# A change to a kernel

A Trainium2 kernel in raw Bass. Each change is traced through the code before it is run; then its result is given, and at the end why.

## The inputs

The reference program's inputs, by name, type and shape:

~~~text
x: float32 [8, 512, 256]
ctx_1024: float32 [8, 512, 256]
mask_1x1xSxS2_bk0: bool [1, 1, 512, 512]
L0_attn_Wq_down: float32 [256, 1024]
L0_attn_Wk_down: float32 [256, 1024]
L0_attn_Wv_down: float32 [256, 1024]
L0_attn_Wq_up_c: float32 [64, 8]
L0_attn_Wq_up_e: float32 [64, 8]
L0_attn_Wk_up_c: float32 [64, 8]
L0_attn_Wk_up_e: float32 [64, 8]
L0_attn_Wv_up: float32 [64, 16]
L0_attn_Wc: float32 [256, 256]
L0_xattn_w_q: float32 [256, 256]
L0_xattn_b_q: float32 [256]
L0_xattn_w_k: float32 [256, 256]
L0_xattn_b_k: float32 [256]
L0_xattn_w_v: float32 [256, 256]
L0_xattn_b_v: float32 [256]
L0_xattn_w_o: float32 [256, 256]
L0_xattn_b_o: float32 [256]
L0_ffn_router_w: float32 [256, 8]
L0_ffn_router_b: float32 [8]
L0_ffn_w1: float32 [8, 256, 1024]
L0_ffn_b1: float32 [8, 1024]
L0_ffn_w2: float32 [8, 1024, 256]
L0_ffn_b2: float32 [8, 256]
~~~

## The kernel

This version passes the check below. Parts that the changes do not touch are left out, as marked.

~~~python
import concourse.bass as bass
from concourse import mybir
from contextlib import ExitStack
F32 = mybir.dt.float32
F32R = mybir.dt.float32r
BF16 = mybir.dt.bfloat16
I32 = mybir.dt.int32
U8 = mybir.dt.uint8
ALU = mybir.AluOpType
ACT = mybir.ActivationFunctionType
AX = mybir.AxisListType
P = 128
B, S, C = 8, 512, 256
H, DH = 16, 16
LAT = 64
TT = S // P
KT = C // P
GROUPS, GH = 4, 4
PAIRS = H // 2
TURNS = 2 * B
NG = TURNS * GROUPS
SPAN = 16 * GROUPS
# ... lines 23 to 28 left out
BIG = float(2 ** 30)
EPS = 1e-5
E_N, DFF, CAP = 8, 1024, 512
NT = B * TT
# ... lines 33 to 36 left out
M_KINDS = ("xt", "qk", "v", "mt", "og", "ot", "y", "xt3", "lg", "bo")
def is_cross(t):
    return t >= B
def turned_by_vector(s):
    return s[0] == "qk" and s[1] == 0 and s[3] == 1
def pooled(s):
    return s[0] == "qk" and (not is_cross(s[1]) or s[2] == 0) and not turned_by_vector(s)
# ... lines 44 to 50 stand in the diff
    at = {}
    def put(u, *step):
        at.setdefault(u, []).append(step)
    for g in range(NG):
        for kt in range(TT):
# ... lines 56 to 60 left out
    for g in range(NG):
# ... lines 62 to 64 left out
        put(16 * g - 7, "shift", g)
        if not is_cross(g // GROUPS):
            for kt in range(TT):
                put(16 * g + 4 * kt + 5, "tri", g, kt)
        put(16 * (g + 1) + 15, "og", g)
# ... lines 70 to 82 stand in the diff
            put(far + (65, 66, 75, 76)[i], "stack", t, i // 2, i % 2)
        put(near + 11, "v", t, 0)
        put(near + 15, "v", t, 1)
        put(own + 50, "resload", t)
        put(after + 3, "ot", t, 0)
# ... lines 88 to 91 left out
        if is_cross(t):
            put(far + (40 if t == B else 20), "split", t)
            put(far - SPAN + 46 if t > B else far + 30, "cload", t)
            put(own + 58, "bias", t)
            put(after + 33, "ln3", t)
            put(after + 45, "table", t)
            put(after + 47, "xt3", t, 0)
            put(after + 51, "xt3", t, 1)
# ... lines 100 to 111 left out
    for u in list(at):
        for s in at[u]:
            if s[0] in M_KINDS and second_reader(s):
                put(u + (0 if s[0] == "xt" and s[1] < 2 else 2), "rest", *s)
    return [s for u in sorted(at) for s in sorted(at[u], key=lambda s: ORDER.get(s[0], len(ORDER)))]
def ordinals(steps, of):
    place = {}
    for s in steps:
        if of(s):
            place[s] = len(place)
    return place
STEPS = program()
M = ordinals(STEPS, lambda s: s[0] in M_KINDS)
BY_M = sorted(M, key=M.get)
HI = ordinals(STEPS, high_first)
FREED = ordinals([s[1:] if s[0] == "rest" else s for s in STEPS if not (s[0] in M_KINDS and second_reader(s))],
                 lambda s: s[0] in M_KINDS and not by_scalar(s))
PO = ordinals(STEPS, pooled)
def attention(nc, x_in, x1, x_out, table, dram, ident, identb, logits):
    ctx = ExitStack()
    with ctx:
        def sb(n, shape, dt):
            return ctx.enter_context(nc.sbuf_tensor(n, shape, dt))
        def sem(n):
            return ctx.enter_context(nc.semaphore(n))
# ... lines 137 to 140 left out
        xin = sb("xin", [P, TT, C], F32)
        xres = sb("xres", [P, TT, C], F32)
        xn = sb("xn", [P, TT, C], F32)
        stats = sb("stats", [P, 2, TT, 6], F32)
        mv = sb("mv", [P, 2, TT, 2], F32)
        lnw = sb("lnw", [P, 2, 4, TT], F32)
# ... lines 147 to 216 left out
        pool_prep = sem("pool_prep")
# ... lines 218 to 227 left out
        pool_chain = sem("pool_chain")
        dve_chain = sem("dve_chain")
        xn_ready = sem("xn_ready")
# ... lines 231 to 234 left out
        m_ready = sem("m_ready")
# ... lines 236 to 246 left out
        pv_done = sem("pv_done")
# ... lines 248 to 277 left out
        def _(sp):
            def xload(t):
                if t > 0:
                    sp.wait_ge(xn_ready, t)
                if is_cross(t):
                    sp.wait_ge(stored, 16 * (t - B + 1))
                sp.dma_start(xin[:, :, :], x_v[t // B][t % B]).then_inc(x_loaded, 16)
# ... lines 285 to 301 left out
            for s in STEPS:
# ... lines 303 to 305 left out
                elif kind == "stack":
                    t, side, r = s[1:]
                    qk = ("qk", t, side, r)
# ... lines 309 to 316 left out
                    elif pooled(qk):
                        sp.wait_ge(q_pool, PO[qk] + 1)
# ... lines 319 to 348 left out
                elif kind == "table":
                    t = s[1]
                    sp.wait_ge(xn3_ready, t - B + 1)
                    sp.dma_start(x_v[3][t - B][:, :, 0:C], xn[:, :, :]).then_inc(rows_stored, 16)
# ... lines 353 to 373 left out
                elif kind == "key":
# ... lines 375 to 377 left out
                    for r in range(2):
                        row = 64 * r + KEY_ROW
                        sp.dma_start(kst[row:row + 1, buf, :, :].bitcast(F32),
                                     key_dram.unsqueeze(1).to_broadcast([1, PAIRS, S])).then_inc(key_row, 16)
# ... lines 382 to 384 left out
        def _(pool):
# ... lines 386 to 389 left out
            nc.gpsimd.memset(tri[:, :], 0.0).then_inc(pool_prep, 1)
            pool.wait_ge(pool_prep, 1)
            nc.gpsimd.affine_select(out=tri[:, S - P:S], in_=tri[:, S - P:S], compare_op=ALU.is_ge, fill=-BIG, base=0,
                                    pattern=[[-1, P]], channel_multiplier=1).then_inc(pool_prep, 1)
            chain = [0]
            def link(ins):
                chain[0] += 1
                ins.then_inc(pool_chain, 1)
                pool.wait_ge(pool_chain, chain[0])
            def deviation(i):
                v, y, a = (lnw[:, i, k, :] for k in range(3))
                link(nc.gpsimd.tensor_scalar(out=v, in0=mv[:, i, :, 1], scalar1=1.0, scalar2=EPS, op0=ALU.mult, op1=ALU.add))
                link(nc.gpsimd.tensor_tensor(out=y, in0=v, in1=half_neg[:, :], op=ALU.pow))
                link(nc.gpsimd.tensor_tensor(out=a, in0=y, in1=y, op=ALU.mult))
                link(nc.gpsimd.tensor_tensor(out=a, in0=a, in1=v, op=ALU.mult))
                link(nc.gpsimd.tensor_scalar(out=a, in0=a, scalar1=-0.5, scalar2=1.5, op0=ALU.mult, op1=ALU.add))
                link(nc.gpsimd.tensor_tensor(out=y, in0=y, in1=a, op=ALU.mult))
            def normalize(x, i, done):
                for t in range(TT):
                    last = nc.gpsimd.tensor_scalar(out=xn[:, t, :], in0=x[:, t, :], scalar1=mv[:, i, t, 0:1],
                                                   scalar2=lnw[:, i, 1, t:t + 1], op0=ALU.subtract, op1=ALU.mult)
                last.then_inc(done, 1)
            def split(hi, lo, src, done):
                link(nc.gpsimd.tensor_scalar(out=hi, in0=src, scalar1=1.0, scalar2=0.0, op0=ALU.mult, op1=ALU.add))
                nc.gpsimd.tensor_tensor(out=lo, in0=src, in1=hi.bitcast(F32), op=ALU.subtract).then_inc(done, 1)
            def run(steps):
                for s in steps:
                    kind = s[0]
# ... lines 418 to 424 stand in the diff
                        if t - 4 >= B:
                            pool.wait_ge(m_ready, M[("xt3", t - 4, 1)] + 1)
                            pool.wait_ge(rows_stored, 16 * (t - 4 - B + 1))
                        normalize(xin, 0, xn_ready)
                    elif kind == "ln3":
# ... lines 430 to 432 left out
                        pool.wait_ge(m_ready, M[("xt", ahead, 1)] + 1)
                        if t > B:
                            pool.wait_ge(m_ready, M[("xt3", t - 1, 1)] + 1)
# ... lines 436 to 441 left out
                    elif kind == "rotate" and pooled(("qk",) + s[1:]):
                        s = ("qk",) + s[1:]
                        t, side, r = s[1:]
                        if is_cross(t):
                            pool.wait_ge(h_done, HI[s] + 1)
                            link(nc.gpsimd.tensor_tensor(out=rope[:, r, :], in0=rope[:, r, :], in1=some_key[:, :], op=ALU.mult))
                        else:
                            evicted(pool, s)
                            src, turn = (rope_of(s)[:, i, :] for i in range(2))
                            link(nc.gpsimd.tensor_tensor(out=turn, in0=turn, in1=sinb, op=ALU.mult))
                            link(nc.gpsimd.tensor_tensor(out=src, in0=src, in1=turn, op=ALU.add))
                    elif kind == "split_qk" and pooled(("qk",) + s[1:]):
# ... lines 454 to 456 left out
                        src = rope[:, r, :] if is_cross(t) else rope_of(("qk",) + s[1:])[:, 0, :]
                        split(qk_h[:, side, r, :], qk_l[:, side, r, :], src, q_pool)
                    elif kind == "tri":
# ... lines 460 to 462 left out
                        nc.gpsimd.affine_select(out=own, in_=own, compare_op=ALU.is_ge, fill=0.0, base=0,
                                                pattern=[[0, GH], [1, P]], channel_multiplier=-1).then_inc(tri_done, 1)
                    elif kind == "split":
                        t = s[1]
                        pool.wait_ge(c_loaded, 16 * (t - B + 1))
                        if t > B:
                            pool.wait_ge(m_ready, M[("v", t - 1, 1)] + 1)
                        split(ct_h[:, :, :], ct_l[:, :, :], craw[:, :, :], ct_split)
                    elif kind == "wsplit":
                        i = s[1]
                        used = (("qk", B - 1, 1, 1), ("v", B - 1, 1), ("y", B - 1, 1))[i]
                        pool.wait_ge(w_raw, (32, 48, 64)[i])
                        pool.wait_ge(m_ready, M[used] + 1)
                        if i == 0:
                            for side in range(2):
                                link(nc.gpsimd.tensor_scalar(out=wqk[:, 0, side, :, :], in0=craw[:, side, :].rearrange("p (a c) -> p a c", a=KT),
                                                             scalar1=1.0, scalar2=0.0, op0=ALU.mult, op1=ALU.add))
                                last = nc.gpsimd.tensor_tensor(out=wqk[:, 1, side, :, :], in0=craw[:, side, :].rearrange("p (a c) -> p a c", a=KT),
                                                               in1=wqk[:, 0, side, :, :].bitcast(F32), op=ALU.subtract)
# ... lines 482 to 495 left out
            nc.gpsimd.memset(vals[:, :, :, :].rearrange("p a b c -> p (a b c)"), 1.0).then_inc(pool_prep, 1)
# ... lines 497 to 500 left out
        def _(pe):
# ... lines 502 to 528 left out
            def run(steps, masked):
                for s in steps:
# ... lines 531 to 535 left out
                    if kind == "pv":
# ... lines 537 to 552 left out
                        if kt == TT - 1 and j == GH - 1:
                            last.then_inc(pv_done, 1)
# ... lines 555 to 595 left out
                    elif kind in ("xt", "xt3"):
                        t, k = s[1:]
                        if kind == "xt":
                            pe.wait_ge(xn_ready, t + 1)
# ... lines 600 to 604 left out
                        for tt in range(TT):
                            if kind == "xt3" and t == TURNS - 1 and k == 0:
                                if tt < TT - 1:
                                    pe.wait_ge(xn3_last, tt + 1)
# ... lines 609 to 631 left out
                    elif kind == "v":
# ... lines 633 to 638 left out
                        for i in range(2):
                            tt = 2 * s[2] + i
# ... lines 641 to 661 left out
                    elif kind == "y":
# ... lines 663 to 668 left out
                        for i in range(2):
                            tt = 2 * s[2] + i
                            last = three(bank[:, i * C:(i + 1) * C], lambda p, k: wo[:, p, k, :], slice(0, C),
                                         ot_h, ot_l, slice(tt * P, (tt + 1) * P), True)
                    if kind in M_KINDS:
                        last.then_inc(m_ready, 1)
# ... lines 675 to 700 left out
            with pe.If(varies == 0):
                run(STEPS[turn:], False)
            with pe.If(varies != 0):
                for s in STEPS[turn:]:
                    run([s], s[0] in ("st", "p1") and is_cross(s[1] // GROUPS))
        @block.scalar
        def _(act):
            def clear(buf):
                for rows, value, done in ((kst, zero, kst_zero), (qst, unit, qst_ones)):
                    for half in range(2):
                        nc.scalar.activation(rows[:, buf, 4 * half:4 * half + 4, :], value[:, :].unsqueeze(2).to_broadcast([P, 4, S]),
# ... lines 712 to 727 left out
            first = STEPS.index(("xt", 0, 1)) + 1
            scores = STEPS.index(("st", 0, 0, 0))
            def step(s):
                kind = s[0]
                if kind == "st":
# ... lines 733 to 735 left out
                    nc.scalar.activation(probs[:, kt, j, 0:n], ps_st[:, i % 2, 0:n], ACT.Exp,
                                         scale=float(DH) ** -0.5).then_inc(exp_done, 1)
                elif kind == "pv" and s[2:] == (TT - 1, GH - 1):
                    g = s[1]
                    act.wait_ge(pv_done, g + 1)
                    if g > 0:
                        act.wait_ge(m_ready, M[("og", g - 1)] + 1)
                    nc.scalar.activation(oraw[:, :], ps_o[:, :], ACT.Copy).then_inc(o_raw, 1)
                elif high_first(s):
                    bank = m_bank(s)
                    act.wait_ge(m_ready, M[s] + 1)
                    if kind == "xt":
# ... lines 748 to 750 left out
                    elif kind == "xt3":
                        t, k = s[1:]
                        if t > B:
                            act.wait_ge(m_ready, M[("lg", t - 1, 1)] + 1)
                        elif k == 0:
                            act.wait_ge(m_ready, M[("bo",)] + 1)
                            act.wait_ge(w_ready, 3)
# ... lines 758 to 764 stand in the diff
                        last.then_inc(h_done, 1)
                    elif kind == "qk" and s[2] == 0:
                        t, side, r = s[1:]
                        act.wait_ge(q_pool, PO[s] - 1)
                        nc.scalar.activation(rope[:, r, :], bank, ACT.Identity, bias=bqk[:, side, r:r + 1]).then_inc(h_done, 1)
                    else:
                        t, side, r = s[1:]
                        act.wait_ge(stacked, 16 * STACK_DMAS * t)
                        nc.scalar.activation(qk_h[:, side, r, :], bank, ACT.Identity, bias=bqk[:, side, r:r + 1]).then_inc(h_done, 1)
            for s in STEPS[:first]:
# ... lines 775 to 780 left out
            for s in STEPS[first:scores]:
# ... lines 782 to 786 left out
            for k in range(KT):
                last = nc.scalar.activation(bv_wide[:, k, :], half_neg[:, 0:1].to_broadcast([P, P]), ACT.Identity, bias=bv[:, k:k + 1], scale=0.0)
            last.then_inc(bv_spread, 1)
            for s in STEPS[scores:]:
                step(s)
        @block.vector
        def _(dve):
            chain = [0]
            def link(ins):
                chain[0] += 1
                ins.then_inc(dve_chain, 1)
                dve.wait_ge(dve_chain, chain[0])
# ... lines 799 to 804 left out
            def run(steps):
                for s in steps:
                    kind = s[0]
                    if kind in ("ln", "ln3"):
                        t = s[1]
                        i = 0 if kind == "ln" else 1
                        src, done = ((xin, stats_ready), (xres, stats3_ready))[i]
                        if kind == "ln":
                            dve.wait_ge(x_loaded, 16 * (t + 1))
                            if t > 0:
                                dve.wait_ge(xn_ready, t)
# ... lines 816 to 819 left out
                        for tt in range(TT):
                            last = nc.vector.bn_stats(stats[:, i, tt, :], src[:, tt, :])
                        link(last)
                        for tt in range(TT):
                            last = nc.vector.bn_aggr(mv[:, i, tt, :], stats[:, i, tt, :])
                        last.then_inc(done, 1)
                        if kind == "ln3" and t == TURNS - 1:
                            dve.wait_ge(last_deviation, 1)
                            for tt in range(TT):
                                nc.vector.tensor_scalar(out=xn[:, tt, :], in0=xres[:, tt, :], scalar1=mv[:, 1, tt, 0:1],
                                                        scalar2=lnw[:, 1, 1, tt:tt + 1], op0=ALU.subtract, op1=ALU.mult
                                                        ).then_inc(xn3_last if tt < TT - 1 else xn3_ready, 1)
                    elif kind == "p1":
# ... lines 833 to 837 left out
                        if i == 0:
                            dve.wait_ge(pool_prep, 3)
                        if n == 0 and g >= 2:
                            dve.wait_ge(m_ready, M[("mt", g - 2)] + 1)
                        bank = ps_p1[:, i % 3, 0:keys]
                        if is_cross(g // GROUPS):
                            nc.vector.tensor_reduce(mx[:, g % 2, at:at + 1], bank, AX.X, ALU.max).then_inc(max_done, 1)
                        else:
# ... lines 846 to 851 stand in the diff
                    elif kind not in M_KINDS or high_first(s):
                        continue
                    bank = m_bank(s)
                    dve.wait_ge(m_ready, M[s] + 1)
                    if high_first(s):
                        dve.wait_ge(h_done, HI[s] + 1)
                    if kind in ("xt", "ot"):
                        hi, lo = (xt_h, xt_l) if kind == "xt" else (ot_h, ot_l)
                        nc.vector.tensor_tensor(out=lo[:, s[2], :], in0=bank, in1=hi[:, s[2], :].bitcast(F32),
                                                op=ALU.subtract).then_inc(m_free, 1)
                    elif kind == "qk":
                        t, side, r = s[1:]
                        if turned_by_vector(s):
# ... lines 865 to 868 left out
                            nc.vector.tensor_tensor(out=a, in0=bank, in1=cosb, op=ALU.mult)
# ... lines 870 to 872 left out
                            link(nc.vector.tensor_tensor(out=b, in0=b, in1=sinb, op=ALU.mult))
                            link(nc.vector.tensor_tensor(out=a, in0=a, in1=b, op=ALU.add))
                            link(nc.vector.tensor_copy(qk_h[:, side, r, :], a))
                            nc.vector.tensor_tensor(out=qk_l[:, side, r, :], in0=a, in1=qk_h[:, side, r, :].bitcast(F32),
                                                    op=ALU.subtract).then_inc(q_vector, 1)
                            dve.wait_ge(q_vector, side + 1)
                        elif not is_cross(t):
# ... lines 880 to 884 left out
                            nc.vector.tensor_tensor(out=a, in0=bank, in1=cosb, op=ALU.mult)
                            nc.vector.stream_shuffle(b, bank, [i ^ 8 for i in range(32)]).then_inc(m_free, 1)
                        else:
                            nc.vector.scalar_tensor_tensor(out=qk_l[:, side, r, :], in0=bank, scalar=bqk[:, side, r:r + 1],
                                                           in1=qk_h[:, side, r, :].bitcast(F32), op0=ALU.add,
# ... lines 890 to 897 stand in the diff
                            out = vals[:, t % 2, 2 * s[2] + i, 0:H * VW].rearrange("p (h e) -> p h e", e=VW)[:, :, 0:DH]
                            src = bank[:, i * C:(i + 1) * C].rearrange("p (h d) -> p h d", h=H)
                            last = nc.vector.tensor_copy(out, src)
                        last.then_inc(m_free, 1)
                    elif kind == "bo":
                        nc.vector.tensor_tensor(out=bo[:, :], in0=bank[:, 0:C], in1=bo[:, :], op=ALU.add).then_inc(m_free, 1)
                    elif kind == "lg":
                        at = (s[1] - B) * TT + 2 * s[2]
                        nc.vector.tensor_tensor(out=logits[:, at:at + 2, :], in0=bank[:, 0:2 * E_N].rearrange("p (t e) -> p t e", e=E_N),
                                                in1=rb[:, :].unsqueeze(1).to_broadcast([P, 2, E_N]), op=ALU.add).then_inc(m_free, 1)
                    elif kind == "mt":
                        if s[1] > 0:
                            dve.wait_ge(shifted, 32 * s[1])
                        nc.vector.tensor_scalar(out=shift[:, :], in0=bank[0:16, 0:P], scalar1=-1.0, scalar2=None,
                                                op0=ALU.mult).then_inc(m_free, 1)
                    elif kind == "og":
# ... lines 914 to 918 left out
                        nc.vector.tensor_tensor(
                            out=ocomp[:, :, (g % GROUPS) * GH * DH:(g % GROUPS + 1) * GH * DH].rearrange("p q (j d) -> p q j d", d=DH),
                            in0=bank.rearrange("p (q j d) -> p q j d", q=TT, d=32)[:, :, :, 0:DH],
                            in1=rec[:, g % 2, :].rearrange("p (q j) -> p q j", q=TT).unsqueeze(3).to_broadcast([P, TT, GH, DH]),
                            op=ALU.mult).then_inc(m_free, 1)
                    elif kind == "y":
                        t = s[1]
                        if is_cross(t):
                            dve.wait_ge(res_bias, t - B + 1)
                        else:
                            dve.wait_ge(xres_loaded, 16 * (t + 1))
# ... lines 930 to 936 stand in the diff
                    last = nc.vector.tensor_tensor(out=head_order(wqk[:, 1, i, ct, :]), in0=head_from(turned[i][:, ct * C:(ct + 1) * C]),
                                                   in1=head_order(wqk[:, 0, i, ct, :]).bitcast(F32), op=ALU.subtract)
                last.then_inc(prep_lo, 1)
            first = STEPS.index(("ln", 0)) + 1
            second = STEPS.index(("rest", "xt", 0, 1)) + 1
            third = STEPS.index(("qk", 0, 1, 1)) + 1
            fourth = STEPS.index(("rest", "xt", 1, 1)) + 1
            nc.vector.memset(ones, 1.0)
            run(STEPS[:first])
            dve.wait_ge(mask_loaded, 16)
            mask_link(nc.vector.tensor_scalar(out=mask_ones, in0=mask_u8, scalar1=1.0, scalar2=None, op0=ALU.mult))
            mask_link(nc.vector.tensor_scalar(out=lower_t[:, :, :], in0=mask_u8, scalar1=BIG, scalar2=-BIG, op0=ALU.mult, op1=ALU.add))
# ... lines 949 to 952 left out
            mask_link(nc.vector.tensor_tensor(out=differs, in0=keepers, in1=keep_all, op=ALU.subtract), False)
            dve.wait_ge(mask_mm, 2)
            mask_link(nc.vector.tensor_reduce(vary_sum, ps_m[:, 1, 0:TT], AX.X, ALU.add))
            nc.vector.tensor_scalar(out=vary[0:1, 0:1], in0=vary_sum[0:1, 0:1], scalar1=0.0, scalar2=None, op0=ALU.is_gt)
            mask_link(nc.vector.tensor_scalar(out=alike, in0=vary_sum, scalar1=0.0, scalar2=None, op0=ALU.is_equal))
            mask_link(nc.vector.tensor_tensor(out=key_cols, in0=keepers.unsqueeze(2).to_broadcast([P, TT, P]),
                                              in1=alike.unsqueeze(2).to_broadcast([P, TT, P]), op=ALU.mult), False)
            low_qk(0)
            low_qk(1)
            run(STEPS[first:second])
# ... lines 963 to 972 stand in the diff
            dve.wait_ge(mask_mm, 3)
            mask_link(nc.vector.tensor_copy(key_mask, ps_o[0:1, :]), False)
            run(STEPS[fourth:])
def mixture(nc, out, table, logits, dram, ident, identb):
    ctx = ExitStack()
    with ctx:
        def sb(n, shape, dt):
            return ctx.enter_context(nc.sbuf_tensor(f"moe_{n}", shape, dt))
        def sem(n):
            return ctx.enter_context(nc.semaphore(f"moe_{n}"))
# ... lines 983 to 997 stand in the diff
        begins = sb("begins", [P, 2, 2], F32)
        need = sb("need", [P, 1], F32)
        up_above = sb("up_above", [P, 2, P], F32)
        up_tied = sb("up_tied", [P, 2, P], F32)
        picked = sb("picked", [P, 2, P], F32)
        rank = sb("rank", [P, 2, P], F32)
        place = sb("place", [P, E_N, NT], I32)
        place_hi = sb("place_hi", [P, E_N, NT], I32)
        place_lo = sb("place_lo", [P, E_N, NT], I32)
        one = sb("one", [P, P], F32)
        before = sb("before", [P, P], BF16)
        own_row = sb("own_row", [P, E_N], BF16)
        same = sb("same", [P, P], BF16)
# ... lines 1011 to 1013 left out
        iota = sb("iota", [P, HI], I32)
        tile_no = sb("tile_no", [P, NT], I32)
        part_no = sb("part_no", [P, 1], F32)
        part_i = sb("part_i", [P, 1], I32)
        hot_hi = sb("hot_hi", [P, 2, NT, HI], BF16)
        hot_lo = sb("hot_lo", [P, 2, NT, LO], BF16)
        hot_id = sb("hot_id", [P, 2, NT, 2, LO], BF16)
# ... lines 1021 to 1023 left out
        ids = sb("ids", [P, E_N, CT], I32)
# ... lines 1025 to 1031 left out
        tok_h = sb("tok_h", [P, 2, KT, CAP], F32R)
        tok_l = sb("tok_l", [P, 2, KT, CAP], F32R)
        relu = sb("relu", [P, 2, CAP], F32)
        hid_h = sb("hid_h", [P, 4, CAP], F32R)
        hid_l = sb("hid_l", [P, 4, CAP], F32R)
# ... lines 1037 to 1039 left out
        ps_h = ctx.enter_context(nc.psum_tensor("moe_ps_h", [P, 2, S], F32))
        ps_y = ctx.enter_context(nc.psum_tensor("moe_ps_y", [P, CT, S], F32))
        in_loaded = sem("in_loaded")
        consts = sem("consts")
        pool_chain = sem("pool_chain")
        dve_chain = sem("dve_chain")
        scores_stored = sem("scores_stored")
        scored = sem("scored")
# ... lines 1048 to 1053 stand in the diff
        begins_ready = sem("begins_ready")
        rank_ready = sem("rank_ready")
        place_turned = sem("place_turned")
        hot_ready = sem("hot_ready")
        id_sum = sem("id_sum")
# ... lines 1059 to 1079 left out
        def hid(buf, e, ft):
            if e == E_N - 1 and ft >= 4:
                term = 0 if buf is hid_h else 1
                return w1[:, (e + 1) % 2, term, (ft - 4) // 2, (ft - 4) % 2 * CAP:((ft - 4) % 2 + 1) * CAP]
# ... lines 1084 to 1086 left out
        def _(sp):
# ... lines 1088 to 1099 left out
            with nc.allow_non_contiguous_dma(reason="8 scores of a row"):
# ... lines 1101 to 1105 left out
        def _(pool):
            n = 0
            for op in (
# ... lines 1109 to 1112 left out
                lambda: nc.gpsimd.iota(iota[:, :], pattern=[[1, HI]], base=0, channel_multiplier=0),
                lambda: nc.gpsimd.iota(tile_no[:, :], pattern=[[1, NT]], base=0, channel_multiplier=0),
                lambda: nc.gpsimd.iota(part_i[:, :], pattern=[[1, 1]], base=0, channel_multiplier=1),
# ... lines 1116 to 1119 left out
            ):
                n += 1
                op().then_inc(pool_chain, 1)
                pool.wait_ge(pool_chain, n)
            pool.sem_inc(consts, 1)
# ... lines 1125 to 1134 left out
            def scatter(e):
                if e > 0:
                    pool.wait_ge(scattered, 16 * CT * e)
                for c in range(CT):
                    pool.wait_ge(weighted, CT * e + (c + 1))
                    nc.gpsimd.indirect_dma_start(out=out[:, :], out_offset=bass.IndirectOffsetOnAxis(ap=ids[:, e, c:c + 1], axis=0),
                                                 in_=part[:, e % 2, c, :], in_offset=None, compute_op=ALU.add).then_inc(scattered, 16)
# ... lines 1142 to 1147 left out
                    gather(e + 2)
                scatter(e)
        @block.tensor
        def _(pe):
            pe.wait_ge(scored, 1)
# ... lines 1153 to 1161 stand in the diff
                nc.tensor.matmul(ps_h[:, 1, 2 * k + 1:2 * k + 2], same[:, :], sums[:, k, 0:1], start=False, stop=(k == 1))
            for h in range(2):
                last = nc.tensor.matmul(ps_h[:, 0, 0:1], same[:, :], sums[:, 0, h:h + 1], start=(h == 0), stop=(h == 1))
            last.then_inc(begins_ready, 1)
            pe.wait_ge(rank_ready, 1)
# ... lines 1167 to 1169 left out
            pe.wait_ge(consts, 1)
            def list_ids(e):
# ... lines 1172 to 1177 left out
                for t in range(NT):
                    last = nc.tensor.matmul(ps_a[0:HI, 0, 0:2 * LO], hot_hi[:, q, t, :], hot_id[:, q, t, :, :].rearrange("p a b -> p (a b)"),
                                            start=(t == 0), stop=(t == NT - 1))
# ... lines 1181 to 1201 left out
            def hidden(e, ft):
# ... lines 1203 to 1207 left out
                for k in range(KT):
                    if ft == 0:
                        pe.wait_ge(t_free, KT * e + k + 1)
                    for wp, xp in ((0, tok_h), (0, tok_l), (1, tok_h)):
                        last = nc.tensor.matmul(ps_h[:, i % 2, :], w1[:, q, wp, k, ft * P:(ft + 1) * P], xp[:, q, k, :],
# ... lines 1213 to 1239 left out
            def keep_busy(n):
                for _ in range(n):
                    nc.tensor.matmul(ps_y[:, CT - 1, :], same[:, :], above[:, :, :].rearrange("p h k -> p (h k)").bitcast(BF16),
# ... lines 1243 to 1266 left out
            pe.wait_ge(w_low, 4 * E_N)
            for ft in range(FT):
                hidden(E_N - 1, ft)
            last_results()
        @block.scalar
# ... lines 1272 to 1277 stand in the diff
                    act.wait_ge(w_loaded[q], 32 * (e // 2 + 1))
                    if e >= 2:
                        act.wait_ge(y_ready, FT * (e - 1))
                if part < 2:
# ... lines 1282 to 1293 left out
            for e in range(E_N):
                for ft in range(FT):
# ... lines 1296 to 1299 left out
                    nc.scalar.activation(relu[:, i % 2, :], ps_h[:, i % 2, :], ACT.Relu, bias=b1[:, e, ft:ft + 1]).then_inc(relu_done, 1)
                    if i >= 4:
                        act.wait_ge(y_ready, min(i - 3, (E_N - 1) * FT))
                    nc.scalar.activation(hid(hid_h, e, ft), ps_h[:, i % 2, :], ACT.Relu, bias=b1[:, e, ft:ft + 1]).then_inc(hid_high, 1)
# ... lines 1304 to 1308 left out
        def _(dve):
            n = [0]
            def link(ins):
                n[0] += 1
                ins.then_inc(dve_chain, 1)
                dve.wait_ge(dve_chain, n[0])
            link(nc.vector.tensor_reduce(top[:, :], logits[:, :, :], AX.X, ALU.max))
            nc.vector.tensor_tensor(out=logits[:, :, :], in0=logits[:, :, :], in1=top[:, :].unsqueeze(2).to_broadcast([P, NT, E_N]),
# ... lines 1317 to 1343 stand in the diff
                        last = nc.vector.tensor_scalar(out=flags[:, h, :], in0=score[:, h, :], scalar1=limit, scalar2=0.0,
                                                       op0=op, op1=ALU.add, accum_out=sums[:, i, h:h + 1])
            dve.wait_ge(consts, 1)
            link(last)
            link(nc.vector.tensor_tensor(out=same_before[:, :], in0=same[:, :], in1=before[:, :], op=ALU.mult))
# ... lines 1349 to 1351 left out
            nc.vector.tensor_scalar(out=need[:, :], in0=ps_h[:, 0, 0:1], scalar1=-1.0, scalar2=float(CAP), op0=ALU.mult, op1=ALU.add)
            link(nc.vector.tensor_copy(begins[:, :, :], ps_h[:, 1, 0:4].rearrange("p (k h) -> p k h", k=2)))
            for i, (up, flags) in enumerate(((up_tied, tied), (up_above, above))):
                for h in range(2):
                    last = nc.vector.tensor_tensor_scan(out=up[:, h, :], data0=one[:, :], data1=flags[:, h, :],
                                                        initial=begins[:, 1 - i, h:h + 1], op0=ALU.mult, op1=ALU.add)
            link(last)
            link(nc.vector.scalar_tensor_tensor(out=picked[:, :, :], in0=up_tied[:, :, :], scalar=need[:, 0:1], in1=tied[:, :, :],
                                                op0=ALU.is_le, op1=ALU.mult))
            nc.vector.scalar_tensor_tensor(out=rank[:, :, :], in0=up_tied[:, :, :], scalar=need[:, 0:1], in1=up_above[:, :, :],
                                           op0=ALU.min, op1=ALU.add)
            link(nc.vector.tensor_tensor(out=picked[:, :, :], in0=picked[:, :, :], in1=above[:, :, :], op=ALU.add))
            nc.vector.tensor_tensor(out=rank[:, :, :], in0=rank[:, :, :], in1=picked[:, :, :], op=ALU.mult).then_inc(rank_ready, 1)
            dve.wait_ge(place_turned, 1)
            def places(some):
                link(nc.vector.tensor_scalar(out=place[:, some, :], in0=ps_a[:, 1, 0:2 * P].rearrange("p (t e) -> p e t", e=E_N)[:, some, :],
                                             scalar1=-1.0, scalar2=None, op0=ALU.add))
                link(nc.vector.tensor_scalar(out=place_hi[:, some, :], in0=place[:, some, :], scalar1=4, scalar2=None, op0=ALU.arith_shift_right))
                link(nc.vector.tensor_scalar(out=place_lo[:, some, :], in0=place[:, some, :], scalar1=LO - 1, scalar2=None, op0=ALU.bitwise_and))
            places(slice(0, 1))
            def one_hots(e):
# ... lines 1373 to 1375 left out
                hi, lo = (v[:, e, :].unsqueeze(2) for v in (place_hi, place_lo))
                nc.vector.tensor_tensor(out=hot_hi[:, q, :, :], in0=hi.to_broadcast([P, NT, HI]),
                                        in1=iota[:, :].unsqueeze(1).to_broadcast([P, NT, HI]), op=ALU.is_equal)
                link(nc.vector.tensor_tensor(out=hot_lo[:, q, :, :], in0=lo.to_broadcast([P, NT, LO]),
                                             in1=iota[:, 0:LO].unsqueeze(1).to_broadcast([P, NT, LO]), op=ALU.is_equal))
                nc.vector.tensor_tensor(out=hot_id[:, q, :, 0, :], in0=hot_lo[:, q, :, :],
                                        in1=tile_no[:, :].unsqueeze(2).to_broadcast([P, NT, LO]), op=ALU.mult)
                nc.vector.tensor_scalar(out=hot_id[:, q, :, 1, :], in0=hot_lo[:, q, :, :], scalar1=part_no[:, 0:1], scalar2=None,
                                        op0=ALU.mult).then_inc(hot_ready, 1)
            def take_ids(e):
# ... lines 1386 to 1388 left out
                nc.vector.scalar_tensor_tensor(out=id_tok[:, q, :], in0=ps_a[0:HI, 0, 0:LO], scalar=float(P), in1=id_part[:, q, :],
                                               op0=ALU.mult, op1=ALU.add).then_inc(id_ready, 1)
            def column_ids(e):
                q = e % 2
                dve.wait_ge(id_spread, e + 1)
                link(nc.vector.tensor_tensor(out=id_wide[:, q, :].rearrange("p (j c) -> p j c", j=4),
                                             in0=ps_a[:, 0, 64:64 + LO].rearrange("p (j c) -> p j c", j=4),
                                             in1=quarter[:, :].unsqueeze(2).to_broadcast([P, 4, 4]), op=ALU.mult))
                with nc.allow_low_precision("one of four is not zero"):
                    nc.vector.tensor_reduce(ids[:, e, :], id_wide[:, q, :].rearrange("p (j c) -> p c j", j=4), AX.X,
                                            ALU.add).then_inc(ids_ready, 1)
            def low_w(e, part):
# ... lines 1401 to 1407 left out
                nc.vector.tensor_tensor(out=out_, in0=raw, in1=hi.bitcast(F32), op=ALU.subtract).then_inc(w_low, 1)
            def low_tokens(e, k):
# ... lines 1410 to 1412 left out
                nc.vector.tensor_tensor(out=tok_l[:, e % 2, k, :], in0=ps_a[:, k, :], in1=tok_h[:, e % 2, k, :].bitcast(F32),
                                        op=ALU.subtract).then_inc(t_free, 1)
# ... lines 1415 to 1438 left out
            for e in range(E_N):
                for ft in range(FT):
# ... lines 1441 to 1443 left out
                    nc.vector.tensor_tensor(out=hid(hid_l, e, ft), in0=relu[:, i % 2, :], in1=hid(hid_h, e, ft).bitcast(F32),
                                            op=ALU.subtract).then_inc(hid_low, 1)
# ... lines 1446 to 1463 left out
                for c in range(CT):
# ... lines 1465 to 1468 left out
                    nc.vector.scalar_tensor_tensor(out=part[:, e % 2, c, :], in0=ps_y[:, c, 0:C], scalar=own[:, e % 2, c:c + 1],
                                                   in1=part[:, e % 2, c, :], op0=ALU.mult, op1=ALU.add).then_inc(weighted, 1)
def layout(inputs):
# ... lines 1472 to 1497 left out
    sign = np.where(np.arange(dim) % 2 == 0, -1.0, 1.0).astype(np.float32)[:, None]
# ... lines 1499 to 1535 left out
~~~

## The check

Each version is built for the chip and then run in the instruction-level simulator with its race detector on. The run must end, and the outputs must be finite and agree with the reference within bounds. A version can fail by a data race, a semaphore race, a deadlock, NaN or inf, wrong values, a read of memory that it has not written, or a refusal by the build. The simulator fills memory that was never written with NaN and refuses most reads of bytes that still belong to an earlier tile.

## Change 1, to the kernel above

~~~diff
--- before.py
+++ after.py
@@ -44,7 +44,7 @@
 def high_first(s):
     return s[0] in ("xt", "ot") or (s[0] == "qk" and is_cross(s[1]) and s[2] == 1) or by_scalar(s)
 def by_scalar(s):
-    return s[0] == "xt3" or (s[0] in ("qk", "v") and is_cross(s[1]) and (s[0] == "v" or s[2] == 0))
+    return s[0] == "xt3" or (s[0] == "v" and (is_cross(s[1]) or s[1] == 0)) or (s[0] == "qk" and is_cross(s[1]) and s[2] == 0)
 def second_reader(s):
     return high_first(s) and not by_scalar(s)
 def program():
@@ -70,13 +70,13 @@
     for t in range(TURNS):
         far, near, own, after = (SPAN * (t + i) for i in (-2, -1, 0, 1))
         put(far - SPAN + 14, "xload", t)
-        put(far - 4 if t == 1 else far + 10, "ln", t)
-        put(far - 4 if t == 1 else far + 13, "norm", t)
-        put(far - 4 if t == 1 else far + 15, "scale", t)
+        put(far - 30 if t == 1 else far + 10, "ln", t)
+        put(far - 28 if t == 1 else far + 13, "norm", t)
+        put(far - 12 if t == 1 else far + 15, "scale", t)
         put(far + (17 if t == 1 else 23), "xt", t, 0)
         put(far + (18 if t == 1 else 27), "xt", t, 1)
         for i in range(4):
-            at_qk = far + ((19, 36, 43, 50) if t == 1 else (35, 43, 51, 59))[i]
+            at_qk = far + ((19, 20, 43, 50) if t == 1 else (35, 43, 51, 59))[i]
             put(at_qk, "qk", t, i // 2, i % 2)
             put(at_qk + 2, "rotate", t, i // 2, i % 2)
             put(at_qk + 4, "split_qk", t, i // 2, i % 2)
@@ -418,7 +418,7 @@
                     if kind == "norm":
                         pool.wait_ge(stats_ready, s[1] + 1)
                         deviation(0)
-                    elif kind == "scale":
+                    elif kind == "scale" and s[1] != 1:
                         t = s[1]
                         if t > 0:
                             pool.wait_ge(m_ready, M[("xt", t - 1, 1)] + 1)
@@ -758,7 +758,10 @@
                         nc.scalar.activation(xnt[:, k, :], bank, ACT.Copy).then_inc(h_done, 1)
                     elif kind == "v":
                         t = s[1]
-                        act.wait_ge(pv_done, GROUPS * (t - 1))
+                        if t == 0:
+                            act.wait_ge(pool_prep, 3)
+                        else:
+                            act.wait_ge(pv_done, GROUPS * (t - 1))
                         for i in range(2):
                             out = vals[:, t % 2, 2 * s[2] + i, 0:H * VW].rearrange("p (h e) -> p h e", e=VW)[:, :, 0:DH]
                             last = nc.scalar.activation(out, bank[:, i * C:(i + 1) * C].rearrange("p (h d) -> p h d", h=H), ACT.Copy)
@@ -846,6 +849,13 @@
                             nc.vector.tensor_tensor_reduce(out=bank, in0=bank, in1=tri[:, S - keys:S], scale=1.0, scalar=-3.0e38,
                                                            op0=ALU.add, op1=ALU.max,
                                                            accum_out=mx[:, g % 2, at:at + 1]).then_inc(max_done, 1)
+                    elif kind == "scale" and s[1] == 1:
+                        dve.wait_ge(pool_chain, 12)
+                        dve.wait_ge(m_ready, M[("xt", 0, 1)] + 1)
+                        for tt in range(TT):
+                            last = nc.vector.tensor_scalar(out=xn[:, tt, :], in0=xin[:, tt, :], scalar1=mv[:, 0, tt, 0:1],
+                                                           scalar2=lnw[:, 0, 1, tt:tt + 1], op0=ALU.subtract, op1=ALU.mult)
+                        last.then_inc(xn_ready, 1)
                     if kind == "rest":
                         s = s[1:]
                         kind = s[0]
@@ -890,8 +900,6 @@
                                                            op1=ALU.subtract).then_inc(m_free, 1)
                     elif kind == "v":
                         t = s[1]
-                        if t == 0:
-                            dve.wait_ge(pool_prep, 3)
                         if t >= 2:
                             dve.wait_ge(pv_done, GROUPS * (t - 1))
                         for i in range(2):
@@ -930,7 +938,6 @@
                         res = xres[:, 2 * s[2]:2 * s[2] + 2, :]
                         nc.vector.tensor_tensor(out=res, in0=bank.rearrange("p (i c) -> p i c", i=2), in1=res,
                                                 op=ALU.add).then_inc(m_free, 1)
-            statistics = [("ln", 1)]
             def low_qk(i):
                 dve.wait_ge(prep_hi, i + 1)
                 for ct in range(KT):
@@ -963,10 +970,9 @@
             dve.wait_ge(prep_hi, 3)
             nc.vector.tensor_tensor(out=wv[:, 1, :, :], in0=turned[2].rearrange("p (a c) -> p a c", a=KT),
                                     in1=wv[:, 0, :, :].bitcast(F32), op=ALU.subtract).then_inc(prep_lo, 1)
-            run(statistics)
             run(STEPS[second:third])
             dve.wait_ge(small_loaded, 80)
-            run([s for s in STEPS[third:fourth] if s not in statistics])
+            run(STEPS[third:fourth])
             dve.wait_ge(prep_hi, 4)
             nc.vector.tensor_tensor(out=wo[:, 1, :, :], in0=wc_raw.rearrange("p (a c) -> p a c", a=KT),
                                     in1=wo[:, 0, :, :].bitcast(F32), op=ALU.subtract).then_inc(prep_lo, 1)
@@ -983,15 +989,24 @@
         FT = DFF // P
         CT = CAP // P
         HI, LO = 32, 16
-        BITS = 30
+        HIGH, LOW, HALF = 8, 7, 0.5
         top = sb("top", [P, NT], F32)
         tot = sb("tot", [P, NT], F32)
         score = sb("score", [P, 2, P], F32)
         ge = sb("ge", [P, 2, P], BF16)
-        thr = sb("thr", [P, 1], I32)
-        cand = sb("cand", [P, 1], I32)
-        won = sb("won", [P, 1], I32)
-        cnt = sb("cnt", [P, 1], BF16)
+        bits = sb("bits", [P, 2, P], I32)
+        high = sb("high", [P, 2, P], F32)
+        low = sb("low", [P, 2, P], F32)
+        steps = sb("steps", [P, 4], F32)
+        cand = sb("cand", [P, 4], F32)
+        follow = sb("follow", [P, 4], F32)
+        met = sb("met", [P, 3], F32)
+        won = sb("won", [P, 1], F32)
+        cnt = sb("cnt", [P, 2], BF16)
+        cnt_sign = sb("cnt_sign", [P, 1], BF16)
+        sign = sb("sign", [P, 2, P], BF16)
+        same_half = sb("same_half", [P, P], BF16)
+        half_all = sb("half_all", [P, 1], BF16)
         above = sb("above", [P, 2, P], F32)
         tied = sb("tied", [P, 2, P], F32)
         sums = sb("sums", [P, 2, 2], BF16)
@@ -1048,6 +1063,9 @@
         exp_in = sem("exp_in")
         exp_out = sem("exp_out")
         cnt_ready = sem("cnt_ready")
+        cnt_signs = sem("cnt_signs")
+        cand_ready = sem("cand_ready")
+        same_ready = sem("same_ready")
         cnt_sum = sem("cnt_sum")
         score_turned = sem("score_turned")
         sums_ready = sem("sums_ready")
@@ -1153,9 +1171,15 @@
             for h in range(2):
                 last = nc.tensor.transpose(ps_a[:, 0, h * P:(h + 1) * P], logits[:, h * NT // 2:(h + 1) * NT // 2, :].rearrange("p t e -> p (t e)"), ident[:, :])
             last.then_inc(score_turned, 1)
-            for k in range(BITS):
+            pe.wait_ge(same_ready, 1)
+            for k in range(HIGH + LOW):
+                if k > 0:
+                    pe.wait_ge(cand_ready, k + 1)
+                nc.tensor.matmul(ps_h[:, 0, 0:1], same[:, :], half_all[:, :], start=True, stop=False)
+                pe.wait_ge(cnt_signs, k + 1)
+                nc.tensor.matmul(ps_h[:, 0, 0:1], same_half[:, :], cnt_sign[:, :], start=False, stop=True)
                 pe.wait_ge(cnt_ready, k + 1)
-                nc.tensor.matmul(ps_h[:, 0, 0:1], same[:, :], cnt[:, :], start=True, stop=True).then_inc(cnt_sum, 1)
+                nc.tensor.matmul(ps_h[:, 0, 1:3], same[:, :], cnt[:, :], start=True, stop=True).then_inc(cnt_sum, 1)
             pe.wait_ge(sums_ready, 1)
             nc.tensor.matmul(ps_h[:, 1, 0:4], same_before[:, :], sums[:, :, :].rearrange("p k h -> p (k h)"), start=True, stop=False)
             for k in range(2):
@@ -1272,6 +1296,11 @@
         def _(act):
             act.wait_ge(exp_in, 1)
             nc.scalar.activation(logits[:, :, :], logits[:, :, :], ACT.Exp).then_inc(exp_out, 1)
+            for k in range(HIGH + LOW):
+                act.wait_ge(cand_ready, k + 1)
+                with nc.allow_low_precision("sums of 256 signs are even and exact"):
+                    nc.scalar.activation(sign[:, :, :], high[:, :, :] if k < HIGH else score[:, :, :], ACT.Sign, bias=cand[:, 1:2], scale=-1.0,
+                                         accum_out=cnt_sign[:, :]).then_inc(cnt_signs, 1)
             def high_w(e, part):
                 q = e % 2
                 if part == 0:
@@ -1317,27 +1346,64 @@
                                     op=ALU.subtract).then_inc(exp_in, 1)
             with nc.allow_low_precision("zeros and ones"):
                 link(nc.vector.tensor_reduce(own_row[:, :], identb[:, :].rearrange("p (t e) -> p e t", e=E_N), AX.X, ALU.max))
-            nc.vector.tensor_copy(same[:, :].rearrange("p (t e) -> p t e", e=E_N), own_row[:, :].unsqueeze(1).to_broadcast([P, P // E_N, E_N]))
+            link(nc.vector.tensor_copy(same[:, :].rearrange("p (t e) -> p t e", e=E_N), own_row[:, :].unsqueeze(1).to_broadcast([P, P // E_N, E_N])))
+            nc.vector.memset(half_all[:, :], float(NT * P // 2 // (P // E_N)))
+            nc.vector.tensor_scalar(out=same_half[:, :], in0=same[:, :], scalar1=-HALF, scalar2=None, op0=ALU.mult).then_inc(same_ready, 1)
             dve.wait_ge(exp_out, 1)
             link(nc.vector.tensor_reduce(tot[:, :], logits[:, :, :], AX.X, ALU.add))
             link(nc.vector.reciprocal(tot[:, :], tot[:, :]))
             nc.vector.tensor_tensor(out=logits[:, :, :], in0=logits[:, :, :], in1=tot[:, :].unsqueeze(2).to_broadcast([P, NT, E_N]),
                                     op=ALU.mult).then_inc(scored, 1)
-            nc.vector.memset(cand[:, :], 1 << (BITS - 1))
+            dve.wait_ge(consts, 1)
+            link(nc.vector.tensor_copy(steps[:, :], iota[:, 0:4]))
             dve.wait_ge(score_turned, 1)
             link(nc.vector.tensor_copy(score[:, :, :], ps_a[:, 0, 0:2 * P].rearrange("p (h k) -> p h k", h=2)))
-            for k in range(BITS):
-                bit = 1 << (BITS - 1 - k)
+            link(nc.vector.tensor_scalar(out=bits[:, :, :], in0=score[:, :, :].bitcast(I32), scalar1=2 * LOW, scalar2=None,
+                                         op0=ALU.arith_shift_right))
+            link(nc.vector.tensor_copy(high[:, :, :], bits[:, :, :]))
+            def round_of(k, values, left):
                 with nc.allow_low_precision("counts up to 256 are exact"):
-                    nc.vector.tensor_scalar(out=ge[:, :, :], in0=score[:, :, :], scalar1=cand[:, 0:1].bitcast(F32), scalar2=0.0,
-                                            op0=ALU.is_ge, op1=ALU.add, accum_out=cnt[:, :]).then_inc(cnt_ready, 1)
-                link(nc.vector.tensor_scalar(out=thr[:, :], in0=cand[:, :], scalar1=bit, scalar2=bit >> 1,
-                                             op0=ALU.bitwise_xor, op1=ALU.bitwise_or))
+                    for j in range(2):
+                        last = nc.vector.tensor_scalar(out=ge[:, :, :], in0=values[:, :, :], scalar1=cand[:, j + 2:j + 3], scalar2=0.0,
+                                                       op0=ALU.is_ge, op1=ALU.add, accum_out=cnt[:, j:j + 1])
+                last.then_inc(cnt_ready, 1)
+                if left > 0:
+                    link(nc.vector.scalar_tensor_tensor(out=follow[:, :], in0=steps[:, :], scalar=float(4 ** (left - 1)),
+                                                        in1=cand[:, 0:1].to_broadcast([P, 4]), op0=ALU.mult, op1=ALU.add))
+                else:
+                    link(nc.vector.tensor_scalar(out=follow[:, :], in0=cand[:, 0:1].to_broadcast([P, 4]), scalar1=HALF, scalar2=None, op0=ALU.add))
                 dve.wait_ge(cnt_sum, k + 1)
-                link(nc.vector.tensor_scalar(out=won[:, :], in0=ps_h[:, 0, 0:1], scalar1=float(CAP), scalar2=float(bit),
-                                             op0=ALU.is_ge, op1=ALU.mult))
-                link(nc.vector.tensor_tensor(out=cand[:, :], in0=thr[:, :], in1=won[:, :], op=ALU.bitwise_or))
-            limit = cand[:, 0:1].bitcast(F32)
+                link(nc.vector.tensor_scalar(out=met[:, :], in0=ps_h[:, 0, 0:3], scalar1=float(CAP), scalar2=0.0,
+                                             op0=ALU.is_ge, op1=ALU.add, accum_out=won[:, :]))
+                return nc.vector.scalar_tensor_tensor(out=cand[:, :], in0=won[:, 0:1].to_broadcast([P, 4]), scalar=float(4 ** left),
+                                                      in1=follow[:, :], op0=ALU.mult, op1=ALU.add)
+            nc.vector.tensor_scalar(out=cand[:, :], in0=steps[:, :], scalar1=float(4 ** (HIGH - 1)), scalar2=-HALF,
+                                    op0=ALU.mult, op1=ALU.add).then_inc(cand_ready, 1)
+            dve.wait_ge(cand_ready, 1)
+            for k in range(HIGH):
+                last = round_of(k, high, HIGH - 1 - k)
+                if k < HIGH - 1:
+                    last.then_inc(cand_ready, 1)
+                    dve.wait_ge(cand_ready, k + 2)
+                else:
+                    link(last)
+            link(nc.vector.tensor_scalar(out=bits[:, :, :], in0=score[:, :, :].bitcast(I32), scalar1=4 ** LOW - 1, scalar2=None,
+                                         op0=ALU.bitwise_and))
+            nc.vector.tensor_copy(low[:, :, :], bits[:, :, :])
+            link(nc.vector.tensor_scalar(out=high[:, :, :], in0=high[:, :, :], scalar1=cand[:, 0:1], scalar2=float(4 ** LOW),
+                                         op0=ALU.subtract, op1=ALU.mult))
+            link(nc.vector.tensor_tensor(out=score[:, :, :], in0=high[:, :, :], in1=low[:, :, :], op=ALU.add))
+            nc.vector.tensor_scalar(out=cand[:, :], in0=steps[:, :], scalar1=float(4 ** (LOW - 1)), scalar2=-HALF,
+                                    op0=ALU.mult, op1=ALU.add).then_inc(cand_ready, 1)
+            dve.wait_ge(cand_ready, HIGH + 1)
+            for k in range(LOW):
+                last = round_of(HIGH + k, score, LOW - 1 - k)
+                if k < LOW - 1:
+                    last.then_inc(cand_ready, 1)
+                    dve.wait_ge(cand_ready, HIGH + k + 2)
+                else:
+                    link(last)
+            limit = cand[:, 0:1]
             with nc.allow_low_precision("counts up to 128 are exact"):
                 for i, (flags, op) in enumerate(((above, ALU.is_gt), (tied, ALU.is_equal))):
                     for h in range(2):
~~~

### Trace

1. Hunks in order.
 - `by_scalar` gains `("v",0,*)`. It touches `M`-step sets `HI` and `FREED`, `h_done` and `m_free`.
 - Schedule for t=1: `ln`, `norm`, `scale` and `qk(1,0,1)` move earlier.
 - Pool skips `scale` 1; it touches `xn` and `xn_ready`.
 - ACT takes `v` 0 with `pool_prep` 3; it writes `vals`.
 - DVE takes `scale` 1 with `pool_chain` 12.
 - DVE loses its `pool_prep` wait in `v`, and the `statistics` list goes.
 - In `mixture`: new tiles (`bits`, `high`, `low`, `steps`, `follow`, `met`, `sign` and others) and semaphores `cnt_signs`, `cand_ready`, `same_ready`. PE does three matmuls per round into `ps_h[:,0,0:3]`, ACT runs a Sign loop, and DVE runs a radix-4 search of 8+7 rounds.

2. `v` 0 on ACT. `high_first` includes `by_scalar`, so DVE meets `elif kind not in M_KINDS or high_first(s): continue` and skips it. `second_reader` is false, so no `rest` step appears. `FREED` excludes it and `HI` includes it; both tables are recomputed. ACT ends with `last.then_inc(h_done, 1)`, in step order: xt 0 (-105, -101), v 0 (-53, -49), xt 1 (-47, -46). The wait that PE makes before reusing the bank or reading `vals` is left out, so nothing is concluded from it.

3. Does ACT write `vals` over the later memset of 1.0? `pool_prep` reaches 3 only with that memset: tri memset 1, affine 2, vals 3. `act.wait_ge(pool_prep, 3)` orders it. DVE writes the same half again at t=2, after `pv_done` 4, which follows the PE reads of the ACT data. The removed DVE wait also guarded `tri`; p1 with i==0 keeps `dve.wait_ge(pool_prep, 3)`.

4. Is 12 the right `pool_chain` count? `norm` 0 is at -115, `norm` 1 at -64-28=-92. The first qk of t=0 is at -93, its rotate at -91. Before `norm` 1 ends, Pool has linked only two `deviation` calls of 6, so 12 is the final write of `lnw[:,0,1]`. Later links only raise it.

5. Can DVE stall for ever there? DVE order in `STEPS[second:third]`: ln 1 (-94), qk at -93, -85, -77, scale 1 (-76), qk -69. `norm` 1 needs `stats_ready` 2, from ln 1. Ln 1 needs `xn_ready` 1 from Pool's scale 0 (-113) and `x_loaded` 32 from xload 1 (-114), which needs the same. No cycle. With `statistics` removed, ln 1 runs once, inside this slice.

6. `xn` hazards: DVE waits `m_ready` for xt(0,1), so PE has read the old tile. Its `mv` read is ordered by stats_ready, Pool's chain, then `pool_chain` 12. Next `xin` load waits `xn_ready` 2. Ln 2 waits `xn_ready` 2, so `mv` and `lnw` stay intact.

7. `xn_ready` now has two incrementing engines. Could the second satisfy a wait meant for the first? DVE's increment follows ln 1, which waited for `xn_ready` 1. Pool's third follows `m_ready` of xt(1,1), which PE issues after `xn_ready` 2. The increments are totally ordered, so no semaphore race.

8. `qk(1,0,1)` at -44 interleaves: rotate(1,0,0) -43, rotate(1,0,1) -42, split(1,0,0) -41, split(1,0,1) -40. With one rope buffer, DVE would wait for a split that Pool issues after a rotate waiting for DVE. `rope_of` and DVE's wait are left out, so this stays open; the name with an argument points to several buffers. Stack 0 (-63) precedes the splits.

9. Search arithmetic. Scores are at most 1.0, bits at most 0x3F800000, under 2^30. The shift is 14, so `high` < 4^8 and the low part < 4^7; both exact in fp32. Init: `cand[j] = j*4^7 - 0.5`. DVE counts j=2,3; ACT forms Sign(cand1 - x), never zero because of the half.

10. Sign sum per partition is 256-2n. `half_all` = 32*128//2//16 = 128, and 16 partitions share an expert, so PSUM gets 16*128 - 0.5*sum = n total. Even numbers up to 256 are exact in bf16. `met` compares columns 0:3 with 512 and `won` sums to 0..3. Next cand: `won*4^left + steps*4^(left-1) + base`. At left=0 `follow` adds 0.5, giving an integer in every column.

11. Second phase: `(high-T)*4^7 + low`. A product of a 16-bit integer and 2^14 is exact; the sum may round only above 2^24, far from thresholds under 16384. For high=T it is exactly `low`; for others it is at least 16384 or at most -1. The final is_gt and is_equal against `cand[:,0:1]` therefore select exact ties.

12. `cand_ready`: init 1, rounds 0..6 reach 8, round 7 links without increment, low init gives 9 (HIGH+1), low rounds 0..5 reach 15. DVE waits k+2, then HIGH+k+2: 10 at low k=0. PE and ACT wait k+1, at most 15. All reachable, one incrementer.

13. PSUM: does the `start=True` of columns 1:3 destroy column 0? The Trainium skill on PSUM says `first_mm` clears bits over the bank, not data, and column 0's group has already stopped. PE's next half_all matmul waits `cand_ready` k+1, after DVE read `met`. At k=0 nobody has read `ps_h`. No bank conflict.

14. ACT reads `cand[:,1:2]` and `high` or `score`. DVE rewrites `cand` after `cnt_sum` k+1, which follows `cnt_signs` k+1. `cnt_sign` is rewritten only after the next `cand_ready`, after PE's read. `high` is rewritten after round 7's `cnt_sum`. `allow_low_precision` wraps both bf16 accumulators.

15. `ge` is written twice per round with no wait between. Nobody reads it, and VectorE is a strict FIFO with a pipeline flush between ops, so the writes keep order. How the detector treats such a pair is not shown. `same_ready` follows the linked `same` and the earlier memset. `steps` reads `iota` after `consts` 1. `low` is followed by a later link before it is read.

16. Deadlock in `mixture`: ACT's Sign loop precedes `high_w`, but nothing in the rounds needs weights. PE waits same_ready, issued by DVE before `exp_out`. Closed. New tiles add about 4 KiB per partition; the total cannot be formed.

17. No printed line yields a fault. The riskiest new access is DVE's write of `xn` using `lnw`, closed by `dve.wait_ge(pool_chain, 12)` and the `m_ready` wait. Remaining doubts are the rope interleaving and the doubled `ge` write. The forecast is a pass.

Verdict before the run: it passes the check (chance of passing: 77 in 100).

### Result

The version failed with a data race.

~~~text
RaceCondition: Single-core race (core 0)
WRITE(moe_ge) without proper synchronization with prior op WRITE(moe_ge) which is DVE instruction #2190, but this WRITE is only synchronized with DVE instructions through #2189.
Prior Instruction I-25833 : DVE TensorScalarPtr wait:S[moe_cand_ready]>=1 out=[dt.bfloat16@moe_ge_set:[[256, 128], [1, 256]], dt.bfloat16@moe_cnt_set:[[2, 128], [1, 1]]] in=[dt.float32@moe_high_set:[[256, 128], [1, 256]], dt.float32@moe_cand_set+2:[[4, 128], [1, 1]], 0] op0=AluOpType.is_ge reverse0=False op1=AluOpType.add reverse1=False apply_transpose=False is_tensor_scalar_addr=False is_scalar_tensor_tensor=False is_tensor_tensor_scan=False negate_second_output=False 
Current Instruction I-25834 : DVE TensorScalarPtr out=[dt.bfloat16@moe_ge_set:[[256, 128], [1, 256]], dt.bfloat16@moe_cnt_set+1:[[2, 128], [1, 1]]] in=[dt.float32@moe_high_set:[[256, 128], [1, 256]], dt.float32@moe_cand_set+3:[[4, 128], [1, 1]], 0] op0=AluOpType.is_ge reverse0=False op1=AluOpType.add reverse1=False apply_transpose=False is_tensor_scalar_addr=False is_scalar_tensor_tensor=False is_tensor_tensor_scan=False negate_second_output=False  update:S[moe_cnt_ready]++1
  Fil
~~~

## Trying a fix

The message says that I-25834 writes `moe_ge` while synchronized with DVE only through #2189; the prior write, I-25833, is #2190. Their accumulators `moe_cnt_set` and `moe_cnt_set+1` identify them as `j=0` and `j=1` of `round_of`. Both carry `out=ge[:, :, :]`, and no wait stands between. Step 15 saw the pair but took queue order as enough; the detector wants completion observed. The new `for j in range(2):` set it off. The old round made one such write, followed by a `link`. Linking the `j=0` result supplies the wait, for both phases, since `round_of` serves both. A second `ge` slot would also do but takes SBUF whose total is not printed. The printed rewrites of `met`, `follow`, `cand` and `bits` already have waits between them. The message is cut after "Fil".

~~~diff
--- before.py
+++ after.py
@@ -1367,4 +1367,6 @@
                         last = nc.vector.tensor_scalar(out=ge[:, :, :], in0=values[:, :, :], scalar1=cand[:, j + 2:j + 3], scalar2=0.0,
                                                        op0=ALU.is_ge, op1=ALU.add, accum_out=cnt[:, j:j + 1])
+                        if j == 0:
+                            link(last)
                 last.then_inc(cnt_ready, 1)
                 if left > 0:
~~~

The `j=1` write now waits for the `dve_chain` count of `j=0`, and the links of a round separate it from the next round's `j=0`. `cnt_ready` still rises once per round, on the second count. No space is added, and the link waits only for its own instruction, so no cycle arises. The remaining risk is a hidden fault: the column 0 sum read after `start=True` on columns 1 to 2, or the Sign accumulation. A pass is likely. Chance of passing: 83 in 100.

The patched version passed the check.

The run confirms that a completion wait between the two counts clears the reported race and that no fault hidden behind it fails this check; the patched version was not run on a chip. The patch cures the fault for the check. It gives up the chance for the second count to start before the first is seen complete. The declaration of `ge`, with a slot for each `j`, is the other place to mend.

## Why change 1 failed

The rule that decides the case comes from the message: for this check, two VectorE writes of the same bytes need a completion wait or an explicit drain between them, and queue order is neither. Before the change, a round held a single write of `ge`, and the `link(...)` on `thr` waited for a later Vector instruction before the next round wrote it again.

By the printed lines the pair cannot change a result: none of them reads `ge`, so its final bytes are dead, and the `cnt` columns are disjoint. Some lines of `mixture` are left out, so that no other line reads `ge` is taken from the printed ones.

On a chip. Only the checker objects to this; by the code and the pages no harm to the result on a chip follows (not run).

The trace in hindsight. Step 15 went wrong. It found the exact pair, then closed it with "VectorE is a strict FIFO with a pipeline flush between ops, so the writes keep order". That took the flush as ordering without heeding the Trainium skill on VectorE, which calls it a start-to-start gap and not a visibility fence, and adds that an op that is not held starts earlier. The step left the detector's treatment as unshown. Step 17 is false where it says "No printed line yields a fault": the printed loop in `round_of` is the fault, and the forecast of a pass was wrong with it.

The printed code gave the sign: `link` wraps dependent Vector instructions in a completion wait, and the new loop issues the same `out=` operand twice with none between. A missing reader makes the bytes harmless, not the accesses ordered.

The counts that decide steps 4, 10 and 12 hold: 12 links for `pool_chain`, 16 partitions times 128 in the sign count, and `cand_ready` up to 15. Step 8's open rope question produced no fault in the patched version.

To carry over. When a change turns one instruction with a throwaway `out` and an `accum_out` into a loop, check that each trip has its own `out` bytes or a completion wait or an explicit drain between trips; this check counts any two writes of the same bytes on the VectorE queue with neither a completion wait nor a drain between them as a race, even where nothing reads the bytes.
